# A change to a kernel

A Trainium2 kernel in raw Bass for eight cores. Each change is traced through the code before it is run; then its result is given, and at the end why.

## The inputs

From the reference program:

~~~python
kernel_name = 'mk_macaron_d1_jaxref_1024_bb3f45'
def setup_inputs(seed: int = 0):
    np.random.seed(seed)
    _w = jnp.asarray
    def _L0_attn_setup():
        import jax, jax.numpy as jnp
        import numpy as np
        B, S, E, H = (4, 4096, 1024, 16)
        D = E // H
        def _xavier(key, out_f, in_f):
            lim = float(np.sqrt(6.0 / (in_f + out_f)))
            return jax.random.uniform(key, (out_f, in_f), jnp.float32, -lim, lim)
        def _feature_map(t):
            return jax.nn.elu(t) + 1.0
        key = jax.random.key(seed)
        ks = jax.random.split(key, 9)
        x = jax.random.normal(ks[0], (B, S, E), jnp.float32)
        Wq = _xavier(ks[1], E, E)
        Wk = _xavier(ks[2], E, E)
        Wv = _xavier(ks[3], E, E)
        Wo = _xavier(ks[4], E, E)
        bq = jnp.zeros((E,), jnp.float32)
        bk = jnp.zeros((E,), jnp.float32)
        bv = jnp.zeros((E,), jnp.float32)
        bo = jnp.zeros((E,), jnp.float32)
        return {'x': x, 'Wq': Wq, 'bq': bq, 'Wk': Wk, 'bk': bk, 'Wv': Wv, 'bv': bv, 'Wo': Wo, 'bo': bo}
    _L0_attn_in = _L0_attn_setup()
    def _L0_ffn_setup():
        import jax, jax.numpy as jnp
        import numpy as np
        DIM = 1024
        MOE_HID = 512
        SHARED_HID = 2048
        N_EXPERTS = 16
        TOP_K = 2
        NORM_TOPK_PROB = True
        key = jax.random.key(seed)
        ks = jax.random.split(key, 9)
        s = 0.02
        x = jax.random.normal(ks[0], (2, 1024, DIM), dtype=jnp.float32)
        Wg = jax.random.normal(ks[1], (N_EXPERTS, DIM), dtype=jnp.float32) * s
        We_gate = jax.random.normal(ks[2], (N_EXPERTS, MOE_HID, DIM), dtype=jnp.float32) * s
        We_up = jax.random.normal(ks[3], (N_EXPERTS, MOE_HID, DIM), dtype=jnp.float32) * s
        We_down = jax.random.normal(ks[4], (N_EXPERTS, DIM, MOE_HID), dtype=jnp.float32) * s
        Ws_gate = jax.random.normal(ks[5], (SHARED_HID, DIM), dtype=jnp.float32) * s
        Ws_up = jax.random.normal(ks[6], (SHARED_HID, DIM), dtype=jnp.float32) * s
        Ws_down = jax.random.normal(ks[7], (DIM, SHARED_HID), dtype=jnp.float32) * s
        Wsg = jax.random.normal(ks[8], (1, DIM), dtype=jnp.float32) * s
        return {'x': x, 'Wg': Wg, 'We_gate': We_gate, 'We_up': We_up, 'We_down': We_down, 'Ws_gate': Ws_gate, 'Ws_up': Ws_up, 'Ws_down': Ws_down, 'Wsg': Wsg}
    _L0_ffn_in = _L0_ffn_setup()
    _d = {
        "L0_attn_x": _L0_attn_in["x"],
        "L0_attn_Wq": _L0_attn_in["Wq"],
        "L0_attn_bq": _L0_attn_in["bq"],
        "L0_attn_Wk": _L0_attn_in["Wk"],
        "L0_attn_bk": _L0_attn_in["bk"],
        "L0_attn_Wv": _L0_attn_in["Wv"],
        "L0_attn_bv": _L0_attn_in["bv"],
        "L0_attn_Wo": _L0_attn_in["Wo"],
        "L0_attn_bo": _L0_attn_in["bo"],
        "L0_ffn_Wg": _L0_ffn_in["Wg"],
        "L0_ffn_We_gate": _L0_ffn_in["We_gate"],
        "L0_ffn_We_up": _L0_ffn_in["We_up"],
        "L0_ffn_We_down": _L0_ffn_in["We_down"],
        "L0_ffn_Ws_gate": _L0_ffn_in["Ws_gate"],
        "L0_ffn_Ws_up": _L0_ffn_in["Ws_up"],
        "L0_ffn_Ws_down": _L0_ffn_in["Ws_down"],
        "L0_ffn_Wsg": _L0_ffn_in["Wsg"],
    }
    _x0 = _d["L0_attn_x"]
    _d["L0_attn_x"] = jax.random.normal(jax.random.fold_in(jax.random.key(seed), 1), (8, 2048, 1024), dtype=_x0.dtype)
    del _x0
    return _d
~~~

## The kernel

This version passes the check below. Parts that the changes do not touch are left out, as marked.

~~~python
import numpy as np
from contextlib import ExitStack
import concourse.bass as bass
import concourse.mybir as mybir
from concourse.bass_utils import run_bass_kernel_spmd
F32 = mybir.dt.float32
BF16 = mybir.dt.bfloat16
I32 = mybir.dt.int32
AF = mybir.ActivationFunctionType
ALU = mybir.AluOpType
AX = mybir.AxisListType
D = 1024
T = 2048
NTT = T // 128
# ... lines 15 to 24 left out
FFN1, FFN2 = 0, 1
NYP = (4, 8)
LN_F1, LN_AT, LN_F2 = 0, 1, 2
# ... lines 28 to 31 left out
class Plan:
    def __init__(self, lead, tail):
        self.units = []
        for m in lead.replace(" ", ""):
            if m == "S":
                i = sum(u[0] == "S" for u in self.units)
                self.units.append(("S", i // 4, i % 4))
            else:
                self.units.append(("R", sum(u[0] == "R" for u in self.units), 0))
        self.units += [("S", g, b) for g, b in tail]
        self.S = {(u[1], u[2]): n for n, u in enumerate(self.units) if u[0] == "S"}
        self.R = {u[1]: n for n, u in enumerate(self.units) if u[0] == "R"}
        self.first = {self.S[7, b]: self.S[6, b] for b in range(4)} if len(tail) == 8 else {}
        self.G0, self.D0, self.A0, self.hslot, self.cons = [], [], [], [], []
        g = d = a = i = 0
        for n, u in enumerate(self.units):
# ... lines 48 to 51 left out
            g += 2 if u[0] == "S" else 1
            i += u[0] == "S"
# ... lines 54 to 56 left out
            elif n not in self.first.values():
                self.cons += [("add", a + o + 1) for o in range(8)]
                d += 8
                a += 8
        if len(tail) == 8:
            for n, u in enumerate(self.units):
                if u[0] == "S" and u[1] >= 6:
                    self.hslot[n] = {(6, 0): 0, (6, 1): 1, (7, 0): 2, (7, 1): 3,
                                     (6, 2): 0, (7, 2): 2, (6, 3): 1, (7, 3): 3}[u[1], u[2]]
        self.n_g, self.n_d = g, d
        self.rows = {}
        for k in range(NR):
            self.rows.setdefault(self.R[max(k - 1, 0)] - 1, []).append(k)
P = [Plan("SSSS SSSS SS RRSRRSRRR SRSRRSRRSRRR SRSRRSRRSRRR SRRSRRRSRRRSRRRR SRRSRRRSRRRSRRRR",
          [(7, 0), (7, 1), (7, 2), (7, 3)]),
     Plan("SSSS SSSS SS RRS RRRS RRRS RRRS RRRS RRRS RRRS RRRS RRRS RRRS RRRS RRRS RRRRS RRRRS RRRR",
          [(6, 0), (6, 1), (7, 0), (7, 1), (6, 2), (7, 2), (6, 3), (7, 3)])]
NU = len(P[0].units)
N_G = P[0].n_g
# ... lines 76 to 85 stand in the diff
           **{(P[1].S[0, 1], j): [("ln", 12 + j)] for j in range(4)},
           (P[1].S[0, 2], 0): [("lg", 3)]},
}
for _b in range(3):
    for _j in range(4):
        AUX[FFN1].setdefault((P[0].S[0, _b], _j), []).append(("ln", 4 * _b + 4 + _j))
for _f in (FFN1, FFN2):
    AUX[_f][P[_f].S[1, 0], 3] = [("rank", 0)]
    AUX[_f][P[_f].S[1, 3], 1] = [("idx", 0)]
LG_UNIT = {FFN1: {P[0].S[0, b]: b for b in range(4)}, FFN2: {P[1].S[0, 0]: 2, P[1].S[0, 2]: 3}}
def build():
    nc = bass.Bass("TRN2", target_bir_lowering=False, dynamic_dma_scratch_size=SCRATCH)
    x_in = nc.dram_tensor("x_in", [T, D], F32, kind="ExternalInput")
    Wa = nc.dram_tensor("Wa", [4, 128, NC * D], F32, kind="ExternalInput")
    bq_c = nc.dram_tensor("bq_c", [128, NC], F32, kind="ExternalInput")
    b_r = nc.dram_tensor("b_r", [3, D], F32, kind="ExternalInput")
    wg_c = nc.dram_tensor("wg_c", [128, NC * 17], F32, kind="ExternalInput")
    We = [nc.dram_tensor(f"We{c}", [NEXP * 128, 4096], F32, kind="ExternalInput") for c in range(3)]
    Ws = nc.dram_tensor("Ws", [8 * 128, 6144], F32, kind="ExternalInput")
# ... lines 105 to 107 left out
    with ExitStack() as ctx:
# ... lines 109 to 115 left out
        def sem(name):
            return ctx.enter_context(nc.semaphore(name))
        x_sb = sb("x_sb", [128, NTT, D], F32)
# ... lines 119 to 148 left out
        wts = sb("wts", [128, 3, NTT], F32)
# ... lines 150 to 169 left out
        yp = [sb(f"yp{j}", [128, 2, D], F32, at) for j, at in enumerate(
# ... lines 171 to 200 left out
        pT6 = pb[6][:, :].bitcast(BF16)
        pT7 = pb[7][:, :].bitcast(BF16)
        s_x = [sem(f"x_loaded{t}") for t in range(NTT)]
        s_c = sem("bq_loaded")
        s_wg = sem("wg_loaded")
        s_x1 = [sem(f"xn1_stored{j}") for j in range(8)]
        s_x2 = [sem(f"xn2_stored{j}") for j in range(4)]
        s_w = [[sem(f"w{s}{c}_loaded") for c in range(3)] for s in range(NSTR)]
        s_sl = [sem(f"slab_loaded{c}") for c in range(3)]
        s_sl1 = [sem(f"slab1_loaded{c}") for c in range(3)]
        s_ga = [sem(f"rows_gathered{j}") for j in range(4)]
        s_sc = [sem(f"y_scattered{j}") for j in range(3)]
        s_yp = [sem(f"ypair_loaded{j}") for j in range(8)]
        s_wa = [sem(f"attn_w_loaded{j}") for j in range(4)]
        s_bk = [sem("k_bias_loaded"), sem("v_bias_loaded")]
        s_bo = sem("o_bias_loaded")
        s_out = [sem(f"out_stored{j}") for j in range(2)]
        p_set = sem("pool_consts")
# ... lines 219 to 224 stand in the diff
        e_ix = sem("slots_inverted")
        e_x = sem("rows_transposed")
        e_g = sem("gate_mm")
        e_u = sem("up_mm")
        e_h = sem("h_transposed")
        e_d = sem("down_mm")
        e_k = sem("k_mm")
        e_v = sem("v_mm")
        e_kv = sem("kv_mm")
        e_q = sem("q_mm")
        e_nm = sem("num_mm")
        e_ot = sem("o_transposed")
        e_wo = sem("wo_mm")
        a_sq = sem("std_done")
        a_xn = sem("xn_done")
        a_ln = sem("xnT_copied")
        a_tz = sem("tanh_z")
        a_td = sem("tanh_d")
# ... lines 243 to 249 left out
        a_ot = sem("oT_copied")
# ... lines 251 to 254 left out
        d_lc = sem("logits_copied")
        d_sig = sem("sig_done")
        d_g = sem("gate_steps")
        d_h = sem("h_done")
        d_ht = sem("hT_copied")
        d_ad = sem("x_plus_shared")
        d_c0 = sem("x_plus_first")
        d_cb = sem("x_plus_second")
        d_k = sem("k_features")
        d_kb = sem("kv_block_steps")
        d_ks = sem("k_sums")
        d_va = sem("v_bias_terms")
        d_q = sem("q_features")
        d_den = sem("den_steps")
        d_o = sem("o_scaled")
        d_at = sem("x_plus_attn")
        block = ctx.enter_context(nc.Block())
        NGATE = 50
        G_M, G_TH, G_WL, G_W, G_AB, G_IX = 12, 13, 25, 36, 43, 50
        CONSTS = 14
        def xcol(kc, t0, n):
            return xnT[:, kc, t0:t0 + n]
# ... lines 277 to 283 stand in the diff
            return 16 * (f * of_stream(k % NSTR) + k // NSTR + 1)
        def sl_count(f, g):
            return 16 * (f * 7 + (1 if g == 0 else g))
        def yp_count(f, t):
            return t // 4 + 1 if f == FFN1 else (4 if t % 8 < 4 else 0) + t // 8 + 1
        def slot(l, t):
            return t % 8 if l == LN_F1 else t % 4
        def xnd_stored(e, f):
            for sm in (s_x1, s_x2)[f]:
                e.wait_ge(sm, (32, 64)[f])
        def ln_bank(i):
            return pb[2 + i][:, :].bitcast(BF16) if i < 4 else pT6
        def ln_group(l, t):
            return [b for b, g in enumerate(LN_GROUPS[l]) if g[0] <= t < g[1]][0]
        def slab_of(f, g):
            return slab1 if g == 1 or (f == FFN2 and g == 7) else slab
        def hid(f, n, hc):
            j = P[f].hslot[n]
            return hTs[:, j, hc, :] if j < 2 else hTx[:, j - 2, hc, :]
        @block.tensor
        def _(e):
# ... lines 305 to 314 left out
            def logits(f, b):
                l = LN_F1 if f == FFN1 else LN_F2
                e.wait_ge(a_ln, l * NTT + 4 * b + 4)
                e.wait_ge(d_lc, f * 4 + b)
                bank = lg_bank(f, b)
                for t in range(4 * b, 4 * b + 4):
                    for kc in range(NC):
                        m = e.matmul(pb[bank][:, t * 17:(t + 1) * 17], xcol(kc, t * 128, 128), wg[:, kc, :],
                                     start=(kc == 0), stop=(kc == NC - 1))
                m.then_inc(e_lg, 1)
            def rank(f):
                e.wait_ge(d_g, f * NGATE + G_M)
                e.wait_ge(d_lc, f * 4 + 4)
# ... lines 328 to 334 left out
            def invert(f):
                e.wait_ge(d_g, f * NGATE + G_AB)
# ... lines 337 to 342 left out
            def aux(f, n, j):
                for kind, a in AUX[f].get((n, j), []):
                    if kind == "ln":
                        ln_tile(LN_F1 if f == FFN1 else LN_F2, a)
                    elif kind == "lg":
                        logits(f, a)
# ... lines 349 to 352 left out
            def rows_T(f, n):
                for k in P[f].rows.get(n, []):
# ... lines 355 to 362 left out
            def h_T(f, n):
                if n and P[f].units[n - 1][0] == "R":
# ... lines 365 to 367 left out
                    if k == 0:
                        e.wait_ge(d_g, f * NGATE + 44)
# ... lines 370 to 373 left out
            def down_s(f, n, o0, o1):
                if n < 0 or P[f].units[n][0] != "S" or n in P[f].first.values():
# ... lines 376 to 381 left out
                for o in range(o0, o1):
                    q = P[f].D0[n] + o
                    drained(f, q)
                    for i, p in enumerate(parts):
                        w = slab_of(f, P[f].units[p][1])
                        for hc in range(2):
                            m = e.matmul(pb[2 + q % 4][:, :],
                                         hid(f, p, hc)[:, (o // 2) * 128:(o // 2) * 128 + 128],
                                         w[:, 2, hc * 1024 + (o % 2) * 512: hc * 1024 + (o % 2) * 512 + 512],
                                         start=(i + hc == 0), stop=(p == n and hc == 1))
# ... lines 392 to 406 left out
            def slab_in(f, g, c):
                if g == 1:
                    e.wait_ge(s_sl1[c], 16 * (f + 1))
                elif f == FFN2 and g == 7:
# ... lines 411 to 413 left out
            def drained(f, q):
                if q >= 4:
                    who, cnt = P[f].cons[q - 4]
                    if who == "add":
                        e.wait_ge(d_ad, f * 256 + cnt)
                    else:
                        e.wait_ge(a_y, f * 2 * NR + cnt)
            def ffn(f):
                l = LN_F1 if f == FFN1 else LN_F2
                for n, (kind, a, b) in enumerate(P[f].units):
                    i = f * N_G + P[f].G0[n]
                    if kind == "S":
# ... lines 426 to 428 left out
                        for hc in range(2):
                            if b == 0 and hc == 0:
                                slab_in(f, a, 0)
                            e.wait_ge(a_sg, i + hc)
                            for kc in range(NC):
                                m = e.matmul(pb[0][:, :], w[:, 0, kc * 256 + hc * 128: kc * 256 + hc * 128 + 128],
                                             xcol(kc, b * 512, 512), start=(kc == 0), stop=(kc == NC - 1))
                            m.then_inc(e_g, 1)
                            if hc == 0:
                                h_T(f, n)
                            aux(f, n, 2 * hc)
                            down_s(f, n - 1, 4 * hc, 4 * hc + 2)
                            if b == 0 and hc == 0:
                                slab_in(f, a, 1)
                            e.wait_ge(d_h, i + hc)
                            for kc in range(NC):
                                m = e.matmul(pb[1][:, :], w[:, 1, kc * 256 + hc * 128: kc * 256 + hc * 128 + 128],
                                             xcol(kc, b * 512, 512), start=(kc == 0), stop=(kc == NC - 1))
                            m.then_inc(e_u, 1)
                            aux(f, n, 2 * hc + 1)
                            if hc == 0:
                                down_r(f, n - 1)
                            down_s(f, n - 1, 4 * hc + 2, 4 * hc + 4)
# ... lines 452 to 492 left out
            for t in range(NTT):
# ... lines 494 to 505 left out
                if t == 0:
                    e.wait_ge(s_wa[1], 16)
                    e.wait_ge(a_y, 2 * NR)
                    e.wait_ge(d_ad, 256)
# ... lines 510 to 546 left out
            def out_T(t):
                e.wait_ge(d_o, 3 * t + 3)
                if t:
                    e.wait_ge(a_ot, t)
                of = Ob[:, :, :].rearrange("p h c -> p (h c)")
                for kc in range(NC):
                    m = e.transpose(pT6[:, kc * 128:(kc + 1) * 128], of[:, kc * 128:(kc + 1) * 128], ident[:, :])
                m.then_inc(e_ot, 1)
            def proj(t):
                e.wait_ge(a_ot, t + 1)
                if t == 0:
                    e.wait_ge(s_wa[3], 16)
                for n in range(2):
                    if t:
                        e.wait_ge(d_at, 2 * t - 1 + n)
                    bank = (5, 7)[n]
                    for kc in range(NC):
                        m = e.matmul(pb[bank][:, :], OT[:, t % 2, kc, :], wo[:, kc, n * 512:(n + 1) * 512],
                                     start=(kc == 0), stop=(kc == NC - 1))
                    m.then_inc(e_wo, 1)
            for i in range(NC):
# ... lines 568 to 591 stand in the diff
        def _(e):
            def std(l, b):
                s = slice(*LN_GROUPS[l][b])
                e.wait_ge(d_mv, l * NTT + s.stop)
                e.activation(sd[:, s], mv[:, s, 1], AF.Sqrt,
                             bias=eps[:, :]).then_inc(a_sq, 1)
            def norm(l, t):
                i = l * NTT + t
                e.wait_ge(d_rs, LN_G0[l] + ln_group(l, t) + 1)
                if l == LN_F1 and t >= 8:
                    e.wait_ge(e_ln, i - 7)
                    e.wait_ge(s_x1[t % 8], 16)
                if l != LN_F1:
                    e.wait_ge(e_ln, i - 3)
                if l == LN_F2 and t >= 4:
                    e.wait_ge(s_x2[t % 4], 16 * (t // 4))
                e.activation(xn[slot(l, t)][:, :], x_sb[:, t, :], AF.Identity, bias=nb[:, t:t + 1],
                             scale=rs[:, t:t + 1]).then_inc(a_xn, 1)
            def ln_copy(l, t):
                i = l * NTT + t
                e.wait_ge(e_ln, i + 1)
                e.activation(xnT[:, :, t * 128:(t + 1) * 128], ln_bank(i).rearrange("p (c t) -> p c t", t=128),
                             AF.Copy).then_inc(a_ln, 1)
            def tanh_z(f, b):
                e.wait_ge(d_lc, f * 4 + b + 1)
                e.activation(thz[:, 4 * b:4 * b + 4], L17[:, 4 * b:4 * b + 4, 16], AF.Tanh,
                             scale=0.5).then_inc(a_tz, 1)
            def tanh_d(f):
                e.wait_ge(d_g, f * NGATE + G_TH)
                e.activation(thd[:, :], dm[:, :], AF.Tanh, scale=0.5).then_inc(a_td, 1)
            def aux(f, n, j):
                for kind, a in AUX[f].get((n, j), []):
                    if kind == "ln":
                        ln_copy(LN_F1 if f == FFN1 else LN_F2, a)
            def silu(i):
                e.wait_ge(e_g, i + 1)
                if i >= 2:
                    e.wait_ge(d_h, i - 1)
                e.activation(sg[:, i % 2, :], pb[0][:, :], AF.Silu).then_inc(a_sg, 1)
            def y_copy(f, n):
                if n >= 0 and P[f].units[n][0] == "R":
                    k = P[f].units[n][1]
                    if k >= 3:
                        e.wait_ge(s_sc[k % 3], 16 * (f * of_stream(k % 3) + k // 3))
                    for o in range(2):
                        q = P[f].D0[n] + o
# ... lines 638 to 643 stand in the diff
                    first = f == FFN1 and kind == "S" and a == 0
                    silu(i)
                    aux(f, n, 0)
                    if first and b < 3:
                        norm(LN_F1, 4 * b + 6)
                    if kind == "S":
                        aux(f, n, 1)
# ... lines 651 to 657 stand in the diff
                            tanh_z(f, LG_UNIT[f][n])
                        if a == 1 and b == 0:
                            tanh_d(f)
                    if first and b < 2:
                        std(LN_F1, b + 3)
                        norm(LN_F1, 4 * b + 8)
                        norm(LN_F1, 4 * b + 9)
                    if f == FFN2 and kind == "S" and a == 0 and b == 0:
                        for t in range(12, 16):
                            norm(LN_F2, t)
                    for k in P[f].rows.get(n, []):
                        e.wait_ge(e_x, f * NR + k + 1)
                        e.activation(xgT[:, k % 3, :, :].rearrange("p c t -> p (c t)"), pT6,
                                     AF.Copy).then_inc(a_xt, 1)
                    if f == FFN1 and kind == "S" and a == 7 and b == 3:
                        std(LN_AT, 0)
                        norm(LN_AT, 0)
                        norm(LN_AT, 1)
# ... lines 676 to 678 left out
            for b in range(2):
                std(LN_F1, b)
                for t in (2 * b, 2 * b + 1):
                    norm(LN_F1, t)
# ... lines 683 to 685 left out
            norm(LN_F1, 4)
            norm(LN_F1, 5)
# ... lines 688 to 690 left out
            for t in range(NTT):
# ... lines 692 to 699 left out
                for n in range(2):
# ... lines 701 to 703 left out
                    e.activation(Vp[t % 2][:, 8 * n:8 * n + 8, 0:64],
                                 pb[2 + n][:, :].rearrange("p (h c) -> p h c", c=64), AF.Copy).then_inc(a_v, 1)
                    if n == 0 and t + 1 < NTT:
                        ln_copy(LN_AT, t + 1)
                if t % 2 == 0 and t < 14:
                    std(LN_AT, t // 2 + 1)
                if t + 2 < NTT:
                    norm(LN_AT, t + 2)
            def q_act(i):
                if i >= 2:
                    e.wait_ge(d_q, i - 1)
                else:
                    e.wait_ge(e_kv, NTT)
                qc = i % NC
                e.wait_ge(e_q, i + 1)
                e.wait_ge(s_c, 16)
                e.activation(eq[:, i % 2, :], pb[i % 2][:, :], AF.Exp, bias=bqs[:, qc:qc + 1]).then_inc(a_eq, 1)
                e.activation(rq[:, i % 2, :], pb[i % 2][:, :], AF.Relu, bias=bqs[:, qc:qc + 1]).then_inc(a_rq, 1)
            for i in range(NC):
                q_act(i)
            for t in range(NTT):
# ... lines 725 to 730 stand in the diff
                if t >= 2:
                    e.wait_ge(e_wo, 2 * (t - 1))
                e.activation(OT[:, t % 2, :, :].rearrange("p c t -> p (c t)"), pT6, AF.Copy).then_inc(a_ot, 1)
                if t in (10, 14):
# ... lines 735 to 742 stand in the diff
            y_copy(FFN2, NU - 1)
        @block.vector
        def _(e):
            def stats(l, t):
                i = l * NTT + t
                if l == LN_F1:
                    e.wait_ge(s_x[t], 16)
                if l == LN_AT:
                    e.wait_ge(d_cb, t + 1)
                if l == LN_F2:
                    e.wait_ge(d_at, 2 * t + 2)
                if i >= 4:
                    e.wait_ge(d_mv, i - 3)
                for c in range(2):
                    e.bn_stats(bst[:, t % 4, 6 * c:6 * c + 6], x_sb[:, t, c * 512:(c + 1) * 512]).then_inc(d_st, 1)
                e.wait_ge(d_st, 2 * i + 2)
                if l and t == 0:
                    e.wait_ge(a_sq, LN_G0[l])
# ... lines 761 to 771 left out
            def logits_copy(f, b):
                e.wait_ge(e_lg, f * 4 + b + 1)
                if f:
                    e.wait_ge(d_g, NGATE)
                    e.wait_ge(a_tz, 4)
                e.tensor_copy(L17[:, 4 * b:4 * b + 4, :].rearrange("p t e -> p (t e)"),
                              lg_ap(lg_bank(f, b), b)).then_inc(d_lc, 1)
            def sig(f, b):
                e.wait_ge(a_tz, f * 4 + b + 1)
                if f:
                    e.wait_ge(d_ad, 256)
                e.tensor_scalar(wts[:, 2, 4 * b:4 * b + 4], thz[:, 4 * b:4 * b + 4], 0.25, 0.25,
                                op0=ALU.mult, op1=ALU.add).then_inc(d_sig, 1)
# ... lines 785 to 789 left out
            def top_first(f):
                g = f * NGATE
                e.wait_ge(d_lc, f * 4 + 4)
# ... lines 793 to 803 left out
                e.scalar_tensor_tensor(gt1[:, :, :], oh1[:, :, :], -1e30, Lg, op0=ALU.mult, op1=ALU.add
                                       ).then_inc(d_g, 1)
            def top_second(f):
                g = f * NGATE
# ... lines 808 to 818 left out
                e.tensor_tensor(M[:, :, :], oh1[:, :, :], oh2[:, :, :], op=ALU.add).then_inc(d_g, 1)
# ... lines 820 to 827 left out
            def weight_rows(f):
                g = f * NGATE
                e.wait_ge(e_rk, f + 1)
                e.wait_ge(d_g, g + 13)
                e.tensor_scalar(cnt, pb[7][:, 256:272], 1.0 / 128, 0.49609375, op0=ALU.mult, op1=ALU.add
                                ).then_inc(d_g, 1)
                e.wait_ge(d_g, g + 14)
                e.tensor_scalar(cnt, cnt, BIG, None, op0=ALU.add).then_inc(d_g, 1)
# ... lines 836 to 843 left out
                e.scalar_tensor_tensor(st, cnt, -1.0, end, op0=ALU.mult, op1=ALU.add).then_inc(d_g, 1)
# ... lines 845 to 849 left out
                e.tensor_scalar(wf, ej, 128.0, pcol[:, :], op0=ALU.mult, op1=ALU.add).then_inc(d_g, 1)
                e.tensor_tensor(m3[:, :, 1:16], e3[:, :, 1:16], e3[:, :, 0:15], op=ALU.is_equal).then_inc(d_g, 1)
                e.wait_ge(d_g, g + 23)
                e.scalar_tensor_tensor(w3[:, :, 1:16], m3[:, :, 1:16], 4096.0, w3[:, :, 1:16],
                                       op0=ALU.mult, op1=ALU.add).then_inc(d_g, 1)
# ... lines 855 to 858 left out
            def slots(f):
                g = f * NGATE
                rkp = pb[7][:, 0:256].rearrange("p (t e) -> p t e", e=16)
                e.wait_ge(d_g, g + 25)
                e.scalar_tensor_tensor(gt2[:, :, :], bass.AP(gv, 16, [[64, 128], [0, 16], [1, 16]]), 128.0, rkp,
                                       op0=ALU.mult, op1=ALU.add).then_inc(d_g, 1)
# ... lines 865 to 872 left out
            def split_slots(f):
                g = f * NGATE
                e.wait_ge(d_g, g + 30)
                e.tensor_scalar(tl, sl, 1.0 / 128, -0.49609375, op0=ALU.mult, op1=ALU.add).then_inc(d_g, 1)
                e.wait_ge(d_g, g + 31)
                e.tensor_scalar(tl, tl, BIG, None, op0=ALU.add).then_inc(d_g, 1)
# ... lines 879 to 881 left out
                e.scalar_tensor_tensor(rr, tl, -128.0, sl, op0=ALU.mult, op1=ALU.add).then_inc(d_g, 1)
                e.wait_ge(a_td, f + 1)
                if f:
                    e.wait_ge(d_cb, NTT)
                e.tensor_scalar(wts[:, 0, :], thd[:, :], 0.25, 0.25, op0=ALU.mult, op1=ALU.add).then_inc(d_g, 1)
                e.tensor_scalar(wts[:, 1, :], thd[:, :], -0.25, 0.25, op0=ALU.mult, op1=ALU.add).then_inc(d_g, 1)
            def tile_hot(f):
                g = f * NGATE
# ... lines 890 to 893 left out
            def tile_fields(f):
                g = f * NGATE
# ... lines 896 to 901 left out
            def row_hot(f, q):
                g = f * NGATE
# ... lines 904 to 908 left out
            def indices(f):
                g = f * NGATE
# ... lines 911 to 916 left out
                e.scalar_tensor_tensor(tk, ixs[:, 0, :], 128.0, ixs[:, 1, :], op0=ALU.mult, op1=ALU.add
                                       ).then_inc(d_g, 1)
                e.wait_ge(d_g, g + 46)
                e.scalar_tensor_tensor(tk, tk, -128.0, em, op0=ALU.add, op1=ALU.add).then_inc(d_g, 1)
# ... lines 921 to 925 left out
                e.scalar_tensor_tensor(em, ixs[:, 2, :], 2048.0, tk, op0=ALU.mult, op1=ALU.add).then_inc(d_g, 1)
                e.wait_ge(d_g, g + 49)
                e.tensor_copy(sca[:, :], em).then_inc(d_g, 1)
            def gate_point(f, n, p):
                if n == P[f].S[0, 3] and p == 4:
                    top_first(f)
                if n == P[f].S[1, 0] and p == 1:
                    top_second(f)
                if n == P[f].S[1, 1]:
# ... lines 935 to 940 left out
                if n == P[f].S[1, 2]:
# ... lines 942 to 947 left out
                if n == P[f].S[1, 3]:
                    if p == 0:
                        row_hot(f, 3)
                    if p == 3:
                        indices(f)
            added = [{}, {}]
            mixed = [0, 0]
            def tail_point(f, n, p):
                for t in COMBINE[f].get((n, p), []):
                    combine(f, t)
                    if f == FFN1:
                        stats(LN_AT, t)
                    if f == FFN1 and t == 1:
                        scales(LN_AT, 0)
            def add_shared(f, n, o0, o1):
                if n < 0 or P[f].units[n][0] != "S" or n in P[f].first.values():
                    return
                kind, a, b = P[f].units[n]
# ... lines 966 to 973 stand in the diff
                            e.wait_ge(d_at, 8 * b + 8)
# ... lines 975 to 980 stand in the diff
                    xs = x_sb[:, t, (o % 2) * 512:(o % 2) * 512 + 512]
                    e.wait_ge(e_d, f * N_D + q + 1)
                    e.scalar_tensor_tensor(xs, pb[2 + q % 4][:, :], wts[:, 2, t:t + 1], xs,
                                           op0=ALU.mult, op1=ALU.add).then_inc(d_ad, 1)
# ... lines 985 to 990 stand in the diff
                e.scalar_tensor_tensor(x_sb[:, t, :], yp[t % NYP[f]][:, 0, :], wts[:, 0, t:t + 1], x_sb[:, t, :],
                                       op0=ALU.mult, op1=ALU.add).then_inc(d_c0, 1)
                e.wait_ge(d_c0, i + 1)
                e.scalar_tensor_tensor(x_sb[:, t, :], yp[t % NYP[f]][:, 1, :], wts[:, 1, t:t + 1], x_sb[:, t, :],
                                       op0=ALU.mult, op1=ALU.add).then_inc(d_cb, 1)
                mixed[f] = i + 1
            def hT_copy(f, n):
                if n >= 0 and P[f].units[n][0] == "R":
                    k = P[f].units[n][1]
                    e.wait_ge(e_h, f * NR + k + 1)
                    e.tensor_copy(hT_r[:, :, :].rearrange("p c t -> p (c t)"), pT7[:, 0:512]).then_inc(d_ht, 1)
            def hidden(f, n, hc):
                i = f * N_G + P[f].G0[n]
                e.wait_ge(a_sg, i + hc + 1)
                e.wait_ge(e_u, i + hc + 1)
                dst = hid(f, n, hc) if P[f].units[n][0] == "S" else h_r[:, :]
                e.tensor_tensor(dst, sg[:, (i + hc) % 2, :], pb[1][:, :], op=ALU.mult).then_inc(d_h, 1)
            def ffn(f):
                for n, (kind, a, b) in enumerate(P[f].units):
# ... lines 1010 to 1017 left out
                    if n in LG_UNIT[f] and not (f == FFN2 and LG_UNIT[f][n] == 2):
                        logits_copy(f, LG_UNIT[f][n])
                    hidden(f, n, 0)
                    if f == FFN1 and a == 0 and b < 2:
                        stats(LN_F1, 4 * b + 8)
                        stats(LN_F1, 4 * b + 9)
                    gate_point(f, n, 1)
                    add_shared(f, n - 1, 2, 4)
                    gate_point(f, n, 2)
                    tail_point(f, n, 2)
                    add_shared(f, n - 1, 4, 6)
                    if n in LG_UNIT[f] and f == FFN2 and LG_UNIT[f][n] == 2:
                        logits_copy(f, LG_UNIT[f][n])
                    hidden(f, n, 1)
                    gate_point(f, n, 3)
                    add_shared(f, n - 1, 6, 8)
                    if n in LG_UNIT[f]:
                        sig(f, LG_UNIT[f][n])
                    if f == FFN1 and a == 0 and b < 2:
                        stats(LN_F1, 4 * b + 10)
                        stats(LN_F1, 4 * b + 11)
# ... lines 1039 to 1047 stand in the diff
                    stats(LN_F1, t)
                scales(LN_F1, b)
            ffn(FFN1)
            for t in range(NTT):
                for n in range(2):
                    j = 2 * t + n
                    e.wait_ge(a_ek, j + 1)
                    if t >= 2:
                        e.wait_ge(e_kv, t - 1)
                    else:
                        e.wait_ge(e_d, N_D)
                    e.scalar_tensor_tensor(Ks[:, t % 2, n * 512:(n + 1) * 512], ek[:, n, :], 1.0, pb[n][:, :],
                                           op0=ALU.min, op1=ALU.max).then_inc(d_k, 1)
                for c in range(t + 3, min(t + 4, NTT)):
                    combine(FFN1, c)
                    stats(LN_AT, c)
                if t % 2 == 0 and t < 14:
                    scales(LN_AT, t // 2 + 1)
            e.memset(KVb[:, :, :], 0.0).then_inc(d_kb, 1)
            e.wait_ge(d_kb, 1)
            e.wait_ge(e_kv, NTT)
            def q_feat(i):
# ... lines 1070 to 1073 left out
                if blk < 2 and qc == 0:
                    e.wait_ge(d_cb, NTT)
                e.scalar_tensor_tensor(QT[blk % 2][:, qc, :], eq[:, i % 2, :], 1.0, rq[:, i % 2, :],
                                       op0=ALU.min, op1=ALU.add).then_inc(d_q, 1)
            def kv_block(j):
# ... lines 1079 to 1092 left out
                for hh in range(2):
                    r = slice(64 * hh, 64 * hh + 64)
                    e.tensor_tensor(KVb[r, p0:p0 + n, 65 * hh:65 * hh + 64], src[r, :, 65 * hh:65 * hh + 64],
                                    vadd[r, p0:p0 + n, :], op=ALU.add).then_inc(d_kb, 1)
            e.wait_ge(s_bk[1], 16)
            for i in range(NC):
                if i < 3:
                    kv_block(i)
                q_feat(i)
            for t in range(NTT):
                e.wait_ge(e_nm, t + 1)
                dn = den[:, t % 2, :]
                for j, n in enumerate((6, 6, 4)):
                    src = pb[2 + j][:, 0:n * 65].rearrange("p (a c) -> p a c", c=65)
                    e.tensor_scalar(den[:, t % 2, 6 * j:6 * j + n], src[:, :, 64], Z_EPS, None, op0=ALU.add
                                    ).then_inc(d_den, 1)
                e.wait_ge(d_den, 4 * t + 3)
                e.reciprocal(dn, dn).then_inc(d_den, 1)
                e.wait_ge(d_den, 4 * t + 4)
                if t:
                    e.wait_ge(e_ot, t)
                for j, n in enumerate((6, 6, 4)):
                    src = pb[2 + j][:, 0:n * 65].rearrange("p (a c) -> p a c", c=65)
# ... lines 1116 to 1121 stand in the diff
                if t:
                    for n in range(2):
                        xs = x_sb[:, t - 1, n * 512:(n + 1) * 512]
                        e.wait_ge(p_bo, t)
                        e.wait_ge(e_wo, 2 * (t - 1) + n + 1)
                        e.tensor_tensor(xs, xs, pb[(5, 7)[n]][:, :], op=ALU.add).then_inc(d_at, 1)
                    stats(LN_F2, t - 1)
# ... lines 1129 to 1135 stand in the diff
                e.wait_ge(p_bo, NTT)
                e.wait_ge(e_wo, 2 * (NTT - 1) + n + 1)
                e.tensor_tensor(xs, xs, pb[(5, 7)[n]][:, :], op=ALU.add).then_inc(d_at, 1)
            stats(LN_F2, NTT - 1)
            scales(LN_F2, 3)
            ffn(FFN2)
        @block.gpsimd
        def _(e):
            r_w = e.to_reg(NEXP * 128 - 1)
            r_x = e.to_reg(T - 1)
            r_y = e.to_reg(2 * T - 1)
            def shared(dst, sems, g, c):
                e.dma_start(dst[:, c, :], Ws[g * 128:(g + 1) * 128, c * 2048:(c + 1) * 2048]).then_inc(sems[c], 16)
            e.dma_start(wg[:, :, :].rearrange("p c g -> p (c g)"), wg_c[:, :]).then_inc(s_wg, 16)
            shared(slab, s_sl, 0, 0)
            e.memset(ident[:, :], 0.0).then_inc(p_set, 1)
            e.memset(upper[:, :], 1.0).then_inc(p_set, 1)
            e.memset(ones[:, :], 1.0).then_inc(p_set, 1)
            e.memset(tri[:, :, :], 1.0).then_inc(p_set, 1)
# ... lines 1155 to 1205 left out
            def next_shared(f, n, c):
                if n < 0 or P[f].units[n][0] != "S" or P[f].units[n][2] != 3 or P[f].units[n][1] in ((1, 7), (1, 6, 7))[f]:
# ... lines 1208 to 1214 left out
            def ffn(f):
                for n, (kind, a, b) in enumerate(P[f].units):
# ... lines 1217 to 1222 left out
                    if kind == "S" and a == 1 and b == 1:
                        e.wait_ge(d_g, f * NGATE + G_WL)
                        for c in range(3):
                            weights(f, 1, c)
                    if kind == "S" and a == 1 and b == 3:
                        e.wait_ge(d_g, f * NGATE + G_IX)
# ... lines 1229 to 1233 left out
                    if kind == "S" and a == 2 and b == 0:
                        e.wait_ge(e_d, f * N_D + P[f].D0[P[f].S[1, 3]] + 8)
# ... lines 1236 to 1247 left out
                    if n and P[f].units[n - 1][0] == "R":
# ... lines 1249 to 1252 left out
                        if f == FFN2 and k == NR - 1:
# ... lines 1254 to 1268 left out
            def add_o_bias(t):
                e.wait_ge(a_xn, NTT + t + 1)
                e.tensor_tensor(x_sb[:, t, :], x_sb[:, t, :], bor[:, :], op=ALU.add).then_inc(p_bo, 1)
            ffn(FFN1)
            bias_rows()
            e.wait_ge(s_yp[3], 32 * yp_count(FFN1, 3))
            attn_w(wk, 0)
            attn_w(wv, 1)
            v_ones()
            attn_w(wq, 2)
            e.wait_ge(s_bo, 16)
            for t in range(12):
                add_o_bias(t)
            e.wait_ge(d_cb, NTT)
            attn_w(wo, 3)
            for t in range(12, NTT):
                add_o_bias(t)
            e.wait_ge(e_kv, NTT)
            for c in range(3):
                shared(slab, s_sl, 0, c)
            for c in range(3):
                shared(slab1, s_sl1, 1, c)
            e.wait_ge(e_wo, 2 * NTT)
# ... lines 1292 to 1297 stand in the diff
        def _(e):
            e.dma_start(bqs[:, :], bq_c[:, :]).then_inc(s_c, 16)
            def store_xn(l, t):
                e.wait_ge(a_xn, l * NTT + t + 1)
                e.dma_start(xnd[t * 128:(t + 1) * 128, :], xn[slot(l, t)][:, :]).then_inc((s_x1 if l == LN_F1 else s_x2)[slot(l, t)], 16)
            def load_pair(f, t):
                if t == 0:
                    for j in range(3):
                        e.wait_ge(s_sc[j], 16 * of_stream(j) * (f + 1))
                if f == FFN1 and t == 4:
                    e.wait_ge(s_wa[1], 16)
                if t >= NYP[f]:
                    e.wait_ge(d_cb, f * NTT + t - NYP[f] + 1)
                for k in range(2):
                    e.dma_start(yp[t % NYP[f]][:, k, :], ypair[k * T + t * 128:k * T + (t + 1) * 128, :]
                                ).then_inc(s_yp[t % NYP[f]], 16)
            for t in range(NTT):
                e.dma_start(x_sb[:, t, :], x_in[t * 128:(t + 1) * 128, :]).then_inc(s_x[t], 16)
            for t in range(NTT):
# ... lines 1317 to 1319 left out
            for t in range(NTT):
                store_xn(LN_F2, t)
            def store_out(b):
                for t in range(4 * b, 4 * b + 4):
                    e.wait_ge(d_cb, NTT + t + 1)
                    e.wait_ge(d_ad, 256 + P[FFN2].A0[P[FFN2].S[7, b]] + 2 * (t % 4) + 2)
                    e.dma_start(out[t * 128:(t + 1) * 128, :], x_sb[:, t, :]).then_inc(s_out[t % 2], 16)
            for t in range(12):
                load_pair(FFN2, t)
            store_out(0)
            for t in range(12, 16):
                load_pair(FFN2, t)
# ... lines 1332 to 1358 left out
    for core in range(8):
# ... lines 1360 to 1369 left out
~~~

## The check

Each version is built for the chip and then run in the instruction-level simulator with its race detector on. The run must end, and the outputs must be finite and agree with the reference within bounds. A version can fail by a data race, a semaphore race, a deadlock, NaN or inf, wrong values, a read of memory that it has not written, or a refusal by the build. The simulator fills memory that was never written with NaN and refuses most reads of bytes that still belong to an earlier tile.

## Change 1, to the kernel above

~~~diff
--- before.py
+++ after.py
@@ -76,10 +76,13 @@
 N_D = P[0].n_d
 COMBINE = [
     {(P[0].S[7, 2], 4): [0], (P[0].S[7, 3], 2): [1], (P[0].S[7, 3], 4): [2]},
-    {(P[1].S[7, 0], 4): [0], (P[1].S[7, 1], 2): [1], (P[1].S[7, 1], 4): [2, 3], (P[1].S[6, 2], 2): [4],
-     (P[1].S[6, 2], 4): [5, 6], (P[1].S[7, 2], 4): [7, 8], (P[1].S[6, 3], 2): [9], (P[1].S[6, 3], 4): [10, 11],
-     (P[1].S[7, 3], 4): [12, 13]},
+    {(P[1].S[7, 1], 4): [0, 1], (P[1].S[6, 2], 2): [2], (P[1].S[6, 2], 4): [3], (P[1].S[7, 2], 2): [4, 5, 6],
+     (P[1].S[7, 2], 4): [7, 8, 9], (P[1].S[6, 3], 2): [10], (P[1].S[6, 3], 4): [11],
+     (P[1].S[7, 3], 2): [12, 13], (P[1].S[7, 3], 4): [14, 15]},
 ]
+SCALE = {(P[1].S[7, 1], 0): [0, 1], (P[1].S[7, 1], 1): [2, 3], (P[1].S[6, 2], 0): [4, 5], (P[1].S[6, 2], 1): [6, 7],
+         (P[1].S[7, 2], 0): [8, 9], (P[1].S[7, 2], 1): [10], (P[1].S[6, 3], 0): [11], (P[1].S[6, 3], 1): [12, 13],
+         (P[1].S[7, 3], 0): [14, 15]}
 AUX = {
     FFN1: {(P[0].S[0, b], 0): [("lg", b)] for b in range(4)},
     FFN2: {(P[1].S[0, 0], 0): [("ln", 10)], (P[1].S[0, 0], 1): [("ln", 11)], (P[1].S[0, 0], 2): [("lg", 2)],
@@ -219,6 +222,8 @@
         p_at = sem("attn_rows_set")
         p_xg = sem("rows_zeroed")
         p_bo = sem("o_bias_added")
+        p_mx = sem("pair_summed")
+        a_mx = sem("pair_scaled")
         e_ln = sem("xn_transposed")
         e_lg = sem("logits_done")
         e_rk = sem("ranks_done")
@@ -277,7 +282,7 @@
         def lg_ap(bank, b):
             return pb[bank][:, b * 68:(b + 1) * 68]
         def lg_bank(f, b):
-            return 6 if f == FFN2 and b < 2 else 7
+            return (6, 0, 7, 7)[b] if f == FFN2 else 7
         def of_stream(j):
             return len(range(j, NR, NSTR))
         def sw(f, k):
@@ -568,24 +573,27 @@
                 q_mm(i)
             for t in range(NTT):
                 num(t)
+                if t in (10, 14):
+                    e.wait_ge(a_ot, t)
+                    logits(FFN2, (t - 10) // 4)
                 if t < 12:
                     q_mm(8 + 2 * t)
                     q_mm(9 + 2 * t)
                 if t >= 6:
                     e.wait_ge(a_ot, t)
+                    if t == 10:
+                        e.wait_ge(d_lc, 5)
                     ln_tile(LN_F2, t - 6)
                 if t:
                     proj(t - 1)
                 if t >= 6:
                     e.wait_ge(a_ln, 2 * NTT + t - 5)
-                if t in (10, 14):
-                    logits(FFN2, (t - 10) // 4)
-                    e.wait_ge(d_lc, 5 + (t - 10) // 4)
                 out_T(t)
             proj(NTT - 1)
             e.wait_ge(d_at, 2 * NTT)
             e.wait_ge(d_o, 3 * NTT)
             e.wait_ge(a_rq, 32)
+            e.wait_ge(d_lc, 6)
             ffn(FFN2)
             down_s(FFN2, NU - 1, 0, 8)
         @block.scalar
@@ -638,6 +646,13 @@
                         e.wait_ge(e_d, f * N_D + q + 1)
                         e.activation(y[k % 3][:, o * 512:(o + 1) * 512], pb[2 + q % 4][:, :],
                                      AF.Copy).then_inc(a_y, 1)
+            def scale_pairs(f, n, hc):
+                for t in SCALE.get((n, hc), []) if f == FFN2 else []:
+                    e.wait_ge(s_yp[t % NYP[f]], 32 * yp_count(f, t))
+                    e.wait_ge(d_g, f * NGATE + G_W)
+                    for k in range(2):
+                        e.activation(yp[t % NYP[f]][:, k, :], yp[t % NYP[f]][:, k, :], AF.Copy,
+                                     scale=wts[:, k, t:t + 1]).then_inc(a_mx, 1)
             def ffn(f):
                 for n, (kind, a, b) in enumerate(P[f].units):
                     i = f * N_G + P[f].G0[n]
@@ -651,7 +666,9 @@
                         if first and b < 3:
                             norm(LN_F1, 4 * b + 7)
                         y_copy(f, n - 1)
+                        scale_pairs(f, n, 0)
                         silu(i + 1)
+                        scale_pairs(f, n, 1)
                         aux(f, n, 2)
                         aux(f, n, 3)
                         if n in LG_UNIT[f]:
@@ -725,6 +742,8 @@
                 if t < 12:
                     q_act(8 + 2 * t)
                     q_act(9 + 2 * t)
+                if t >= 5:
+                    norm(LN_F2, t - 5)
                 if t >= 6:
                     ln_copy(LN_F2, t - 6)
                 e.wait_ge(e_ot, t + 1)
@@ -735,8 +754,6 @@
                     tanh_z(FFN2, (t - 10) // 4)
                 if t % 4 == 0 and t:
                     std(LN_F2, t // 4 - 1)
-                if t >= 5:
-                    norm(LN_F2, t - 5)
             norm(LN_F2, 11)
             std(LN_F2, 3)
             ffn(FFN2)
@@ -966,8 +983,6 @@
                 if o0 == 0:
                     if a:
                         e.wait_ge(d_ad, added[f][b])
-                        if mixed[f]:
-                            e.wait_ge(d_cb, mixed[f])
                     else:
                         e.wait_ge(d_sig, f * 4 + b + 1)
                         if f:
@@ -975,6 +990,8 @@
                             e.wait_ge(a_xn, 2 * NTT + 4 * b + 4)
                         else:
                             e.wait_ge(a_xn, 4 * b + 4)
+                if a and mixed[f]:
+                    e.wait_ge(d_cb, mixed[f])
                 for o in range(o0, o1):
                     t = 4 * b + o // 2
                     q = P[f].D0[n] + o
@@ -985,6 +1002,12 @@
                 added[f][b] = f * 256 + P[f].A0[n] + o1
             def combine(f, t):
                 i = f * NTT + t
+                if f == FFN2:
+                    e.wait_ge(p_mx, t + 1)
+                    e.wait_ge(d_ad, added[f][t // 4])
+                    e.tensor_tensor(x_sb[:, t, :], x_sb[:, t, :], yp[t % NYP[f]][:, 0, :], op=ALU.add).then_inc(d_cb, 1)
+                    mixed[f] = i + 1
+                    return
                 e.wait_ge(s_yp[t % NYP[f]], 32 * yp_count(f, t))
                 e.wait_ge(d_ad, added[f][t // 4])
                 e.wait_ge(d_g, f * NGATE + G_W)
@@ -1039,9 +1062,6 @@
                         scales(LN_F1, b + 3)
                     gate_point(f, n, 4)
                     tail_point(f, n, 4)
-                if f == FFN2:
-                    combine(f, 14)
-                    combine(f, 15)
                 add_shared(f, NU - 1, 0, 8)
             for b in range(3):
                 for t in range(*LN_GROUPS[LN_F1][b]):
@@ -1116,6 +1136,8 @@
                     e.tensor_tensor(Ob[:, 6 * j:6 * j + n, :], src[:, :, 0:64],
                                     bass.AP(den, (t % 2) * 16 + 6 * j, [[32, 128], [1, n], [0, 64]]), op=ALU.mult
                                     ).then_inc(d_o, 1)
+                if t in (10, 14):
+                    logits_copy(FFN2, (t - 10) // 4)
                 if t < 12:
                     q_feat(8 + 2 * t)
                     q_feat(9 + 2 * t)
@@ -1129,7 +1151,6 @@
                 if t % 4 == 0 and t:
                     scales(LN_F2, t // 4 - 1)
                 if t in (10, 14):
-                    logits_copy(FFN2, (t - 10) // 4)
                     sig(FFN2, (t - 10) // 4)
             for n in range(2):
                 xs = x_sb[:, NTT - 1, n * 512:(n + 1) * 512]
@@ -1292,6 +1313,10 @@
             for c in range(3):
                 e.dma_start(wst[0][:, c, :], We[c][0:128, :]).then_inc(s_w[0][c], 16)
             ffn(FFN2)
+            for t in range(NTT):
+                pair = yp[t % NYP[FFN2]]
+                e.wait_ge(a_mx, 2 * t + 2)
+                e.tensor_tensor(pair[:, 0, :], pair[:, 0, :], pair[:, 1, :], op=ALU.add).then_inc(p_mx, 1)
             for j in range(3):
                 e.wait_ge(s_sc[j], 32 * of_stream(j))
         @block.sync
~~~

### Trace

1. Hunks in order.
- COMBINE[FFN2] is rescheduled and a new `SCALE` table is added.
- Semaphores `p_mx` and `a_mx` are new.
- `lg_bank` for FFN2 becomes (6, 0, 7, 7).
- The PE attention loop issues logits earlier, waits `d_lc` 5 at t=10 only, and waits `d_lc` 6 before `ffn(FFN2)`.
- ACT gains `scale_pairs`, in place on `yp`. Its `norm(LN_F2, t - 5)` moves ahead of `ln_copy`.
- DVE `add_shared` waits on `mixed` at every call; `combine` for FFN2 is a single add; combines 14 and 15 leave the end; `logits_copy` moves before `q_feat`.
- Pool gains a 16-trip add loop after `ffn(FFN2)`.

2. Tables. SCALE visits t in the order 0,1 | 2,3 | 4,5 | 6,7 | 8,9 | 10 | 11 | 12,13 | 14,15. COMBINE visits 0,1 | 2 | 3 | 4,5,6 | 7,8,9 | 10 | 11 | 12,13 | 14,15. Both are ascending and complete, so `a_mx` = 2t+2 and `p_mx` = t+1 name exactly tile t. FFN1 cannot hit SCALE keys, because of `if f == FFN2 else []`.

3. Pair data path. For t=0, ACT waits `s_yp[0]` >= 32*5, which is four FFN1 loads plus one. It then waits `d_g` >= 50+36, which covers the `wts[:, 0]` and `wts[:, 1]` writes in `split_slots`. It scales both halves, raising `a_mx` to 2. Pool waits 2 and adds into half 0; DVE waits `p_mx` 1 and adds into `x_sb`, so `d_cb` reaches 17. Could the reload of the slot overtake a reader? `load_pair(FFN2, 8)` waits `d_cb` >= 17, and that follows DVE, which follows Pool, which follows ACT. For t=15, `s_yp[7]` must reach 32*(0+1+1)=64, which is loads 7 and 15 (FFN1 uses only slots 0 to 3). The slot chain holds.

4. Legality. The Pool `tensor_tensor` has two fp32 SBUF inputs and an SBUF output, with no PSUM. The ACT Copy takes a per-partition fp32 [128,1] scale; the Trainium skill (ScalarE: Activation LUTs) gives scale as an immediate or a per-partition pointer operand. The in-place views have identical source and destination. DVE adds `x_sb` to `yp`, all from partition 0.

5. Does the longer chain close a cycle?
- Combines 0,1 sit at (S[7,1], 4); their scales are at ACT (S[7,1], 0), needing only `silu(i)` and the loads.
- Scales 8,9 at ACT (S[7,2], 0) need combines 0,1, two units earlier on DVE. Scale 10 needs combine 2 at (S[6,2], 2). Scale 11 needs combine 3 at (S[6,2], 4).
- Between loads 11 and 12, sync runs `store_out(0)`: `d_cb` >= 20, and the `d_ad` of S[7,0], whose adds run in unit S[7,1]. Both come earlier.
- Scales 12,13 at (S[6,3], 1) need combines 4,5 at (S[7,2], 2), whose scales are at (S[6,2], 0).
- Scales 14,15 at (S[7,3], 0) need combines 6,7, at (S[7,2], 2) and (S[7,2], 4); the DVE's p=2 there wants pair 6, scaled at (S[6,2], 1).
- Combine 9 at (S[7,2], 4) wants scale 9 from hc=0 of that unit. Combine 10 wants (S[7,2], 1). Combines 14,15 want (S[7,3], 0).
Every edge points backwards.

6. Can Pool reach its loop in time? It must finish `ffn(FFN2)` first. `next_shared` returns for groups 6 and 7 of FFN2, and the tail contains no R unit, so the last visible job is that of the final R, seen from unit S[6,0]. The pair loads already need all those scatters. Lines 1249 to 1268 are left out; nothing printed makes Pool wait on tail combines.

7. `x_sb` ordering on DVE. The removed outer wait matters where a combine falls between slices. At (S[6,3], 2), slices 0 to 3 of S[7,2] are added, then combine 10 runs after `d_ad` reaches `added[f][2]`. Then `add_shared(…, 4, 6)` writes tile 10. Is it ordered after combine 10? `if a and mixed[f]: e.wait_ge(d_cb, mixed[f])` now runs at every call, giving `d_cb` >= 27. The last `add_shared(f, NU - 1, 0, 8)` waits `d_cb` 32. `store_out` waits both `d_cb` and the final `d_ad` for each tile, so either order of adds is covered. `d_c0` loses its FFN2 increments; its printed wait remains only on the FFN1 path, with counts 1 to 16.

8. Logits at t=10, bank 6. The bank's last access is the OT copy of tile 9; PE waits `a_ot` >= 10 first. Inside, `a_ln` >= 36 covers token tiles 0 to 3, already awaited at t=9. DVE reads after `e_lg` 5 and raises `d_lc` to 5. PE waits 5 before `ln_tile(4)`, so no write meets the read. Between them `q_mm(28)` and `q_mm(29)` use banks 0 and 1 (`pb[i % 2]`).

9. Logits at t=14, bank 0. The prior user is `q_mm(30)`, issued at t=11 and read by two ACT activations. Is PE ordered after those reads? PE waits `a_ot` >= 14, the copy of tile 13, issued on ACT after `q_act(30)`. ACT is strict FIFO by the Trainium skill (PSUM); and `q_feat(30)` consumes both results before PE can use block 3 of QT (`num` is left out). Columns 68 to 135 hold tiles 4 to 7, matching `lg_ap`. `a_ln` >= 40 covers tile 7, transposed at t=13. The next writer of bank 0 is `ffn(FFN2)`, behind the new `d_lc` 6 wait. `num`'s readers use banks 2 to 4, so there is no neighbour in bank 0.

10. DVE at t=10: it needs `e_nm` 11 and `e_ot` 10, raises `d_o` to 33, then waits `e_lg` 5. PE logits need only `a_ot` 10 and `d_lc` 4. ACT's `q_act(28)` needs `d_q` 27, from `q_feat(26)` at DVE t=9. No cycle. `tanh_z` keeps waiting `d_lc`, and `sig` keeps waiting `a_tz`.

11. Moved norm. At ACT t=9, `norm(LN_F2, 4)` needs group 1 scales. If the groups are fours (LN_GROUPS is left out; the std trips at t=4, 8, 12 suggest it), std(1) was issued at the end of ACT t=8 and DVE finishes scales at the end of its t=8, using `proj(7)` from PE t=8. It also needs `e_ln` >= 33, from PE t=6, and the store of tile 0. Nothing from PE t=9 is needed. t=5 and t=13 follow the same pattern. Norm order, and hence `a_xn` counts, are unchanged.

12. Weighing. The riskiest new access is the three-engine in-place use of `yp`, closed by `e.wait_ge(d_cb, f * NTT + t - NYP[f] + 1)` behind `p_mx` and `a_mx`. Next is bank 0 for logits, closed by `a_ot` >= 14 and `d_lc` 6. No fault emerged; residual risk lies in left-out Pool lines and the address overlaps of `yp`. The forecast is a pass.

Verdict before the run: it passes the check (chance of passing: 82 in 100).

### Result

The version passed the check. It also gave the right result on a Trainium2 chip.

## Why change 1 passed

A near version failed with a data race:

~~~text
RaceCondition: Single-core race (core 0)
READ(x_sb_43) without proper synchronization with prior op WRITE(x_sb_43) which is DVE instruction #1353, but this READ is only synchronized with DVE instructions through #1352.
Prior Instruction I-16623 : DVE TensorTensor out=[dt.float32@x_sb_43_set+10240:[[16384, 128], [1, 1024]]] in=[dt.float32@x_sb_43_set+10240:[[16384, 128], [1, 1024]], dt.float32@yp2_102_set:[[2048, 128], [1, 1024]]] op=AluOpType.add  update:S[x_plus_second]++1
[cut]
~~~

From that version to this one:

~~~diff
--- before.py
+++ after.py
@@ -984,6 +984,4 @@
                     if a:
                         e.wait_ge(d_ad, added[f][b])
-                        if mixed[f]:
-                            e.wait_ge(d_cb, mixed[f])
                     else:
                         e.wait_ge(d_sig, f * 4 + b + 1)
@@ -993,4 +991,6 @@
                         else:
                             e.wait_ge(a_xn, 4 * b + 4)
+                if a and mixed[f]:
+                    e.wait_ge(d_cb, mixed[f])
                 for o in range(o0, o1):
                     t = 4 * b + o // 2
~~~

It could most easily have broken at unit S[6,3] on the vector engine. `(P[1].S[6, 3], 2): [10]` makes combine 10 write tile 10 of `x_sb` between two slices of the shared add of S[7,2]. The next call, `add_shared(f, n - 1, 4, 6)`, has t = 4*2 + 4//2 = 10 and reads and rewrites the same tile. Its wait is `if a and mixed[f]: e.wait_ge(d_cb, mixed[f])`, now outside `if o0 == 0:`, so it asks for 16+10+1 = 27, which is combine 10's own increment.

The near version waited only at o0 = 0, when `mixed` was 26, from combine 9. The message fits: the prior write is a DVE add on `x_sb_43_set+10240`, 10240 = 10*1024, with `update:S[x_plus_second]++1`, and the read is ordered one instruction short. It does not name the reader, but the repair changes only `add_shared`, and of its calls after combine 10 only the one with o0 = 4 reads tile 10.

The rule is in the message and on the skill's VectorE page: program order on that engine does not make a read after write safe.

Before the change S[6,3] at point 2 combined tile 9, whose two slices were already issued, and tile 10 came at point 4, after every slice. The wait at o0 = 0 was therefore enough.

The trace in hindsight. Step 7 decided it: it found combine 10 between the slices, the value 27 and the line that waits for it.

Among the waits left out are these two, neither changing a finding. Step 5 has scales 0,1 "needing only `silu(i)` and the loads"; `scale_pairs` also waits `d_g` 86, as step 3 says. Step 10 says "PE logits need only `a_ot` 10 and `d_lc` 4"; `logits` also waits `a_ln` 36, already met at t=9.

Step 6 gives lines 1249 to 1268 as left out, but line 1253, `if f == FFN2 and k == NR - 1:`, is printed; it holds no wait, so the finding stands.

Steps 6, 9 and 11 leaned partly on left-out lines: Pool's scatter lines, `num` and LN_GROUPS. The pass settles those doubts, and step 12's about `yp` addresses, for the simulator; the chip run gave the right result too.

To carry over. When combines are moved among the slices of an in-place add on VectorE, check for each slice that the combine last issued on its tile is covered by a wait issued between the two; a wait at the first slice of the unit does not cover a combine issued after it.
